# A change to a kernel

A Trainium2 kernel in Tile. Each change is traced through the code before it is run; then its result is given, and at the end why.

## The inputs

From the reference program:

~~~python
kernel_name = 'mk_macaron_d4_jaxref_r8_ad53f2'
~~~

The reference program's inputs, by name, type and shape:

~~~text
L0_attn_input_data: float32 [1, 2048, 128]
L0_attn_qk: float32 [128, 128]
L0_attn_ov: float32 [128, 128]
L0_ffn_W: float32 [128, 128]
L0_ffn_b: float32 [128]
L0_ffn_V_r: float32 [128, 32]
L0_ffn_C: float32 [128, 32]
L1_attn_a: float32 [32, 64]
L1_attn_b: float32 [32, 64]
L1_attn_c: float32 [32, 64]
L1_ffn_w12: float32 [8, 512, 128]
L1_ffn_w3: float32 [8, 128, 256]
L1_ffn_gate_w: float32 [8, 128]
L2_attn_Wq: float32 [128, 128]
L2_attn_bq: float32 [128]
L2_attn_Wk: float32 [128, 128]
L2_attn_bk: float32 [128]
L2_attn_Wv: float32 [128, 128]
L2_attn_bv: float32 [128]
L2_attn_Wo: float32 [128, 128]
L2_attn_bo: float32 [128]
L2_ffn_w_gate: int32 [384, 128]
L2_ffn_w_up: int32 [384, 128]
L2_ffn_w_down: int32 [128, 384]
L3_attn_Wq: float32 [128, 128]
L3_attn_bq: float32 [128]
L3_attn_Wk: float32 [128, 128]
L3_attn_bk: float32 [128]
L3_attn_Wv: float32 [128, 128]
L3_attn_bv: float32 [128]
L3_attn_Wo: float32 [128, 128]
L3_attn_bo: float32 [128]
L3_ffn_q_w: float32 [128, 128]
L3_ffn_k_w: float32 [128, 128]
L3_ffn_v_w: float32 [128, 128]
L3_ffn_out_w: float32 [128, 128]
L3_ffn_gate_w: float32 [128, 128]
L3_ffn_gate_b: float32 [128]
L3_ffn_scale_w: float32 [16, 8]
L3_ffn_n1_g: float32 [128]
L3_ffn_n1_b: float32 [128]
L3_ffn_n2_g: float32 [128]
L3_ffn_n2_b: float32 [128]
L3_ffn_moe_gate_w: float32 [128, 8]
L3_ffn_moe_gate_b: float32 [8]
L3_ffn_w1: float32 [8, 128, 256]
L3_ffn_b1: float32 [8, 256]
L3_ffn_ln_g: float32 [8, 256]
L3_ffn_ln_b: float32 [8, 256]
L3_ffn_w2: float32 [8, 256, 128]
L3_ffn_b2: float32 [8, 128]
L3_ffn_res_scale: float32 [8]
~~~

## The kernel

This version passes the check below. Parts that the changes do not touch are left out, as marked.

~~~python
import math
from contextlib import ExitStack
import numpy as np
import concourse.bass as bass
import concourse.tile as tile
from concourse import mybir
from concourse._compat import with_exitstack
from concourse.masks import make_identity
F32 = mybir.dt.float32
F32R = mybir.dt.float32r
I32 = mybir.dt.int32
U32 = mybir.dt.uint32
# ... lines 13 to 17 left out
P = 128
S = 2048
D = 128
NT = S // P
CW = 512
NC = S // CW
TC = CW // P
E = 8
NH = 16
HD = 8
NG = 4
NEG = -1.0e30
NK = 32
KD = 64
NP = NK // 2
KLEN = 2304
KPAD = P - 1
XT = (S - 1) // P
WTN = 516
@with_exitstack
# ... lines 38 to 48 stand in the diff
        loads[turn["load"] % 3].dma_start(out=t, in_=src)
        turn["load"] += 1
        return t
    def evac(dst, src):
        if turn["evac"] % 2:
            nc.scalar.copy(dst, src)
        else:
            nc.vector.tensor_copy(dst, src)
        turn["evac"] += 1
# ... lines 58 to 63 left out
    def transpose(dst, src):
        pin(nc.tensor.transpose(dst, src, ident))
# ... lines 66 to 93 left out
    before = const.tile([P, P], F32, name="before")
# ... lines 95 to 99 left out
    iota_xi = const.tile([P, XT], I32, name="iota_xi")
    nc.gpsimd.iota(iota_xi, pattern=[[1, XT]], base=0, channel_multiplier=0)
    iota_x = const.tile([P, XT], F32, name="iota_x")
# ... lines 103 to 111 left out
    for c in range(NC):
# ... lines 113 to 131 left out
    def layernorm_chunk(src, dst, c):
        stats = small.tile([P, TC, 6], F32, tag="ln_stats", name="ln_stats")
        mv = small.tile([P, TC, 2], F32, tag="ln_mv", name="ln_mv")
        for t in range(TC):
            nc.vector.bn_stats(stats[:, t, :], src[:, c * TC + t, :])
            nc.vector.bn_aggr(mv[:, t, :], stats[:, t, :])
        rstd = inv_sqrt(small, mv[:, :, 1], [P, TC], "ln")
        for t in range(TC):
            nc.vector.tensor_scalar(
                dst[:, c * TC + t, :], src[:, c * TC + t, :],
                mv[:, t, 0:1], rstd[:, t : t + 1], ALU.subtract, ALU.mult,
            )
    def layernorm(src, dst):
        for c in range(NC):
            layernorm_chunk(src, dst, c)
    def transposed(psum, src, dst):
        for c in range(NC):
            ps = psum.tile([P, CW], F32, tag="tp", name="tp")
            for t in range(TC):
                nc.tensor.transpose(ps[:, t * P : (t + 1) * P], src[:, c * TC + t, :], ident)
            evac(dst[:, c * CW : (c + 1) * CW], ps)
    def normed(psum, want_natural=False):
        xn = act.tile([P, NT, D], F32, tag="xn", name="xn")
        layernorm(x, xn)
        xnT = act.tile([P, S], F32, tag="xnT", name="xnT")
        transposed(psum, xn, xnT)
        return xn, xnT
    def bias_rows(dst, row, n):
        mm(dst, ones[0:1, :], row.unsqueeze(1).to_broadcast([1, n, row.shape[1]]), stop=False)
# ... lines 161 to 163 left out
    def project_to_x(psum, lhsT, weight, row, scale):
        for c in range(NC):
            ps = psum.tile([P, TC, D], F32, tag="tp", name="proj")
# ... lines 167 to 173 left out
    def top2(pool, logits):
        NT = logits.shape[1]
# ... lines 176 to 179 left out
        def wide(v):
            return v.unsqueeze(2).to_broadcast([P, NT, E])
        idx = iota.unsqueeze(1).to_broadcast([P, NT, E])
        idx8 = iota8.unsqueeze(1).to_broadcast([P, NT, E])
# ... lines 184 to 192 left out
        rest = t3("rest")
        nc.vector.scalar_tensor_tensor(rest, oh1, NEG, logits, ALU.mult, ALU.add)
        m2, i2, oh2 = first_max(rest, "2")
# ... lines 196 to 203 left out
    def l0_ffn(w):
        with tc.tile_pool(name="l0f_ps", bufs=2, space=PSUM) as psum:
            _, xnT = normed(psum)
            project_to_x(psum, xnT, w["weff"], w["l0_b"], 0.5)
    def l0_weights(pool):
        w = {n: load(pool, n) for n in ("l0_WT", "l0_VT", "l0_CT", "l0_b", "qk", "ov")}
        with tc.tile_pool(name="l0w_ps", bufs=1, space=PSUM) as psum:
            ps = psum.tile([P, D], F32, name="weff_ps")
            mm(ps, w["l0_VT"], w["l0_CT"])
            w["weff"] = pool.tile([P, D], F32, name="weff")
            nc.vector.tensor_tensor(w["weff"], ps, w["l0_WT"], ALU.add)
        return w
    def l0_attn(w):
        scale = 1.0 / math.sqrt(D)
        half = S // 2
        with ExitStack() as es:
            sb1 = es.enter_context(tc.tile_pool(name="l0a1", bufs=1))
            sb = es.enter_context(tc.tile_pool(name="l0a", bufs=2))
            zT = sb1.tile([P, S], F32, name="zT")
            v = sb1.tile([P, NT, D], F32, name="v")
            with tc.tile_pool(name="l0a_pre", bufs=2, space=PSUM) as psum:
                _, xnT = normed(psum)
                for c in range(NC):
                    ps = psum.tile([P, CW], F32, tag="tp", name="z_ps")
                    mm(ps, w["qk"], xnT[:, c * CW : (c + 1) * CW])
                    evac(zT[:, c * CW : (c + 1) * CW], ps)
                    pv = psum.tile([P, TC, D], F32, tag="pv", name="v_ps")
                    for t in range(TC):
                        i = c * TC + t
                        mm(pv[:, t, :], xnT[:, i * P : (i + 1) * P], w["ov"])
                    evac(v[:, c * TC : (c + 1) * TC, :], pv)
            ps_s = es.enter_context(tc.tile_pool(name="l0a_s", bufs=3, space=PSUM))
            ps_1 = es.enter_context(tc.tile_pool(name="l0a_1", bufs=1, space=PSUM))
            for i in range(NT):
                n = (i + 1) * P
                nh = (n + half - 1) // half
                pr = sb.tile([P, S], F32, tag="pr", name="pr")
                mx = small.tile([P, 2], F32, tag="a_mx", name="a_mx")
                den = small.tile([P, 2], F32, tag="a_den", name="a_den")
                parts = []
                for h in range(nh):
                    wd = min(half, n - h * half)
                    sc = ps_s.tile([P, half], F32, tag="sc", name="sc")
                    for k0 in range(0, wd, CW):
                        kw = min(CW, wd - k0)
                        mm(sc[:, k0 : k0 + kw], zT[:, i * P : (i + 1) * P],
                           xnT[:, h * half + k0 : h * half + k0 + kw])
# ... lines 251 to 255 left out
                    parts.append((sc, wd))
# ... lines 257 to 259 left out
                for h, (sc, wd) in enumerate(parts):
# ... lines 261 to 267 left out
                prT = sb.tile([P, S], F32, tag="prT", name="prT")
                for k0 in range(0, i + 1, TC):
# ... lines 270 to 275 left out
                    evac(prT[:, k0 * P : (k0 + kn) * P], pt[:, : kn * P])
# ... lines 277 to 280 left out
    def krylov(kd):
        with ExitStack() as es:
            sb = es.enter_context(tc.tile_pool(name="kr", bufs=1))
# ... lines 284 to 286 left out
            shift, aT, bT, cT = (load(sb, n) for n in ("shift", "aT", "bT", "cT"))
            blk = sb.tile([P, P], F32, name="blk")
            nc.vector.memset(blk, 0.0)
            nc.vector.memset(blk[0:KD, 0:KD], 1.0)
            nc.vector.memset(blk[KD:P, KD:P], 1.0)
# ... lines 292 to 307 left out
            nc.vector.tensor_copy(A, shift.unsqueeze(1).to_broadcast([P, NP, P]))
            nc.vector.tensor_copy(A[0:KD, :, KD - 1], an[0:KD, :])
            nc.vector.tensor_copy(A[KD:P, :, P - 1], an[KD:P, :])
            AT = mats.tile([P, NP, P], F32, tag="AT", name="AT")
            for q in range(0, NP, TC):
# ... lines 313 to 315 left out
                evac(AT[:, q : q + TC, :], ps)
            L = sb.tile([P, NP, KD], F32, name="L")
            nc.vector.tensor_copy(L[:, :, 0], cT)
            NR = S // KD
            R = sb.tile([P, NP, NR], F32, name="R")
            nc.vector.tensor_copy(R[:, :, 0], bT)
            def grow(vecs, mat, n):
# ... lines 323 to 325 left out
                evac(vecs[:, :, n : 2 * n], ps)
            def squared(lhsT, rhs, tag):
                new = mats.tile([P, NP, P], F32, tag=tag, name=tag)
                for q in range(0, NP, TC):
# ... lines 330 to 332 left out
                    evac(new[:, q : q + TC, :], ps)
                return new
            power = 1
            while True:
                if power < KD:
                    grow(L, A, power)
                else:
                    grow(R, AT, power // KD)
                power *= 2
                if power == S:
                    break
                A2 = squared(AT, A, "A") if 2 * power < S else None
                AT = squared(A, AT, "AT")
                A = A2
            Rb = sb.tile([P, NP, KD], F32, name="Rb")
            nc.vector.memset(Rb, 0.0)
            nc.vector.tensor_copy(Rb[0:KD, :, 0:NR], R[0:KD, :, :])
            nc.vector.tensor_copy(Rb[KD:P, :, NR : 2 * NR], R[KD:P, :, :])
            kk = sb.tile([P, NP // 2, KD], F32, name="kk")
            ps = ps_m.tile([P, NP // 2, KD], F32, tag="km", name="kk_ps")
            for p in range(NP):
                r0 = (p % 2) * KD
                mm(ps[r0 : r0 + KD, p // 2, :], Rb[:, p, :], L[:, p, :])
            nc.vector.tensor_copy(kk, ps)
            zero = sb.tile([NK, KPAD], F32, name="zero")
            nc.vector.memset(zero, 0.0)
            nc.sync.dma_start(out=kd[:, 0:KPAD], in_=zero)
            rows = kd.rearrange("(q s) m -> s q m", s=4)
            for s in range(4):
                nc.sync.dma_start(
                    out=rows[s][:, KPAD : KPAD + S].rearrange("q (j i) -> j q i", i=KD),
                    in_=kk[s * NR : (s + 1) * NR, :, :],
                )
    def l1_conv(kd):
        HP = 8
        DH = D // NK
        with ExitStack() as es:
            sb1 = es.enter_context(tc.tile_pool(name="cv1", bufs=1))
            sb = es.enter_context(tc.tile_pool(name="cv", bufs=4))
            psum = es.enter_context(tc.tile_pool(name="cv_ps", bufs=2, space=PSUM))
            xn = act.tile([P, NT, D], F32, tag="xn", name="xn")
            layernorm(x, xn)
            rev = sb1.tile([P, NT, D], F32, name="rev")
            for c in range(NC):
                ps = psum.tile([P, TC, D], F32, tag="rv", name="rev_ps")
                mm(ps, anti, xn[:, c * TC : (c + 1) * TC, :])
                evac(rev[:, c * TC : (c + 1) * TC, :], ps)
            for hg in range(NK // HP):
                py = psum.tile([P, NT, HP * DH], F32, tag="py", name="py")
                for hh in range(HP):
                    h = hg * HP + hh
                    tz = sb.tile([P, S], F32, tag="tz", name="tz")
                    loads[h % 2].dma_start(
                        out=tz,
                        in_=bass.AP(tensor=kd.tensor, offset=kd.offset + h * KLEN, ap=[[1, P], [1, S]]),
# ... lines 388 to 394 left out
    def l1_ffn(w):
        HB = 2
        with ExitStack() as es:
            sb1 = es.enter_context(tc.tile_pool(name="m1", bufs=1))
            sb = es.enter_context(tc.tile_pool(name="m", bufs=3))
            psum = es.enter_context(tc.tile_pool(name="m_ps", bufs=2, space=PSUM))
            _, xnT = normed(psum)
            pl = psum.tile([P, NT, E], F32, tag="tp", name="pl")
            for i in range(NT):
                mm(pl[:, i, :], xnT[:, i * P : (i + 1) * P], w["l1_gT"])
            logits = sb1.tile([P, NT, E], F32, name="logits")
            nc.vector.tensor_copy(logits, pl)
            (p1, _, oh1), (p2, _, oh2) = top2(sb1, logits)
            gate = sb1.tile([P, NT, E], F32, name="gate")
            g2 = sb1.tile([P, NT, E], F32, name="g2")
            nc.vector.tensor_tensor(gate, oh1, p1.unsqueeze(2).to_broadcast([P, NT, E]), ALU.mult)
            nc.vector.tensor_tensor(g2, oh2, p2.unsqueeze(2).to_broadcast([P, NT, E]), ALU.mult)
            nc.vector.tensor_tensor(gate, gate, g2, ALU.add)
            nc.vector.tensor_scalar_mul(gate, gate, 0.5)
            for c in range(NC):
                xc = xnT[:, c * CW : (c + 1) * CW]
                for e in range(E):
                    hid = sb.tile([P, HB, CW], F32, tag="hid", name="hid")
                    for hb in range(HB):
                        p_1 = psum.tile([P, CW], F32, tag="h1", name="h1")
                        p_2 = psum.tile([P, CW], F32, tag="h2", name="h2")
                        mm(p_1, w["l1_w12T"][:, e, hb * P : (hb + 1) * P], xc)
                        mm(p_2, w["l1_w12T"][:, e, (HB + hb) * P : (HB + hb + 1) * P], xc)
# ... lines 423 to 425 left out
                    for t in range(TC):
                        for hb in range(HB):
                            mm(po[:, t, :], hid[:, hb, t * P : (t + 1) * P], w["l1_w3T"][:, e, hb, :],
# ... lines 429 to 434 left out
    def l2_weights(pool):
        w = {}
        with tc.tile_pool(name="l2i", bufs=1) as tmp:
            for n in ("l2_wgT", "l2_wuT", "l2_wdT"):
                wi = load(tmp, n, dtype=I32)
                w[n] = pool.tile(list(wi.shape), F32, tag=n, name=n)
                nc.vector.tensor_copy(w[n], wi)
                nc.vector.tensor_scalar_mul(w[n], w[n], float(np.float32(1.0 / 127.0)))
        return w
    def l2_ffn(w):
        HB = 3
        with ExitStack() as es:
            sb = es.enter_context(tc.tile_pool(name="f2", bufs=2))
            psum = es.enter_context(tc.tile_pool(name="f2_ps", bufs=2, space=PSUM))
            _, xnT = normed(psum)
            for c in range(NC):
                xc = xnT[:, c * CW : (c + 1) * CW]
                hid = sb.tile([P, HB, CW], F32, tag="hid", name="hid")
                for hb in range(HB):
                    pg = psum.tile([P, CW], F32, tag="pg", name="pg")
                    pu = psum.tile([P, CW], F32, tag="pu", name="pu")
                    mm(pg, w["l2_wgT"][:, hb * P : (hb + 1) * P], xc)
                    mm(pu, w["l2_wuT"][:, hb * P : (hb + 1) * P], xc)
                    nc.scalar.activation(hid[:, hb, :], pg, AF.Silu)
                    nc.vector.tensor_tensor(hid[:, hb, :], hid[:, hb, :], pu, ALU.mult)
                po = psum.tile([P, TC, D], F32, tag="po", name="po")
                for t in range(TC):
                    for hb in range(HB):
                        mm(po[:, t, :], hid[:, hb, t * P : (t + 1) * P], w["l2_wdT"][:, hb, :],
                           start=hb == 0, stop=hb == HB - 1)
                add_to_x(c, po, 0.5)
    def split_rows(pool, tag):
        hi = pool.tile([P, CW], F32R, tag=tag + "_hi", name=tag + "_hi")
        lo = pool.tile([P, CW], F32R, tag=tag + "_lo", name=tag + "_lo")
        return hi, lo
    def heads_attention(es, psum, project, v_of, causal, exp_scale, finish):
# ... lines 471 to 522 stand in the diff
        def score(u, t, kc, p):
            qc, g = u
            qp, mx = queries[u]
            diag = causal and kc == qc
            wd = (t + 1) * P if diag else CW
            sc = ps_s.tile([P, 2, CW], F32, tag="sc", name="sn")
            for j in range(2):
                r = slice(j * KD, (j + 1) * KD)
                mm(sc[:, j, :wd], qp[r, p, t * P : (t + 1) * P],
                   kp[r, 2 * g + p, kc * CW : kc * CW + wd])
            if diag:
                nc.vector.tensor_tensor(
                    sc[:, :, wd - P : wd], sc[:, :, wd - P : wd],
                    mask_qk.unsqueeze(1).to_broadcast([P, 2, P]), ALU.add,
                )
            nc.vector.tensor_reduce(mx[:, t, 2 * p : 2 * p + 2, kc], sc[:, :, :wd], AX.X, ALU.max)
        def maxima(u):
            qc, g = u
            qp, mx = queries[u]
            nk = qc + 1 if causal else NC
            m = small.tile([P, TC, 4], F32, tag="h_m", name="h_m")
            nc.vector.tensor_reduce(m, mx[:, :, :, :nk], AX.X, ALU.max, negate=True)
# ... lines 545 to 550 left out
            pt = psum.tile([8, CW], F32, tag="tp", name="mt_ps")
# ... lines 552 to 556 left out
            nc.scalar.copy(mT, pt)
            for s in range(4):
                r = (s % 2) * KD + KR
                nc.sync.dma_start(
                    out=qp[r : r + 2, s // 2, :].bitcast(F32), in_=mT[2 * s : 2 * s + 2, :].bitcast(F32)
# ... lines 562 to 564 left out
        def weight(u, kb, p):
            qc, g = u
            qp, _ = queries[u]
            diag = causal and kb >= qc * TC
            off = (kb - qc * TC) * P if diag else 0
            tiles = []
            for j in range(2):
                sc = psum.tile([P, CW], F32, tag="tp", name="st")
                r = slice(j * KD, (j + 1) * KD)
                mm(sc[:, off:], kp[r, 2 * g + p, kb * P : (kb + 1) * P], qp[r, p, off:])
                tiles.append(sc)
            for sc in tiles:
# ... lines 577 to 582 left out
                weighted.setdefault((u, kb), []).append(pr)
        def accumulate(u, kb):
            qc, g = u
            nkb = (qc + 1) * TC if causal else NT
            off = (kb - qc * TC) * P if causal and kb >= qc * TC else 0
# ... lines 588 to 590 left out
            for s, pr in enumerate(weighted.pop((u, kb))):
                v0 = (4 * g + s) * HV
                mm(av[s * 32 : (s + 1) * 32, off:], va_flat[:, kb, v0 : v0 + 32],
# ... lines 594 to 596 left out
        def close(u):
            qc, g = u
            if g == 0:
                contexts[qc] = sp.tile([P, TC, D], F32, tag="ctx_c", name="ctx_c")
            ot = small.tile([P, CW], F32, tag="h_ot", name="h_ot")
            nc.scalar.copy(ot, outs.pop(u))
            yield 1
            pt = psum.tile([P, TC, P], F32, tag="tp", name="ot_ps")
# ... lines 605 to 608 left out
            nc.vector.reciprocal(rd, pt4[:, :, :, HD])
            nc.vector.tensor_tensor(
                contexts[qc][:, :, g * 32 : (g + 1) * 32].rearrange("p t (s d) -> p t s d", d=HD),
                pt4[:, :, :, 0:HD], rd.unsqueeze(3).to_broadcast([P, TC, 4, HD]), ALU.mult,
            )
            if g == NG - 1:
                yield 1
                ctx_c = contexts.pop(qc)
                ps = psum.tile([P, CW], F32, tag="tp", name="ctx_tp")
                for t in range(TC):
                    transpose(ps[:, t * P : (t + 1) * P], ctx_c[:, t, :])
                ctxT = sp.tile([P, CW], F32, tag="ctxT", name="ctxT")
# ... lines 621 to 631 stand in the diff
        ready = {}
        last = None
        def run(tasks):
            for _, task in tasks:
                after = next(task, None)
# ... lines 637 to 643 stand in the diff
            w = weights[nw] if nw < len(weights) else None
            if w and ready.get(w[0], n + 1) > n:
                w = None
            if s and units.index(s[0]) > units.index(weights[nw][0]) + 2:
                s = None
            if s and s[1:] == (0, 0):
                k = units.index(s[0]) + 1
                if k < len(units):
                    begin(units[k])
# ... lines 653 to 667 left out
            if s and (ns == len(scores) or scores[ns][0] != s[0]):
# ... lines 669 to 672 left out
    def rope_attention(pre, wp, causal):
        with ExitStack() as es:
            sb1 = es.enter_context(tc.tile_pool(name=pre + "1", bufs=1))
            sb = es.enter_context(tc.tile_pool(name=pre + "2", bufs=2))
            psum = es.enter_context(tc.tile_pool(name=pre + "_ps", bufs=3, space=PSUM))
# ... lines 678 to 689 stand in the diff
                halves = []
                for half, name in (("A", "cos"), ("B", "sin")):
                    ps = psum.tile([P, CW], F32, tag="tp", name="pj")
# ... lines 693 to 699 stand in the diff
                nc.gpsimd.tensor_tensor(halves[0], halves[0], halves[1], ALU.add)
                nc.scalar.copy(hi, halves[0])
                nc.gpsimd.tensor_tensor(lo, halves[0], hi.bitcast(F32), ALU.subtract)
            def v_of(c):
                ps = psum.tile([P, TC, D], F32, tag="tp", name="v_ps")
                bias_rows(ps, wp[pre + "_bv"], TC)
                for t in range(TC):
                    i = c * TC + t
                    mm(ps[:, t, :], xnT[:, i * P : (i + 1) * P], wp[pre + "_v"],
# ... lines 709 to 712 left out
                ps = psum.tile([P, TC, D], F32, tag="tp", name="proj")
# ... lines 714 to 718 left out
            heads_attention(es, psum, project, v_of, causal, 1.0 / math.sqrt(HD), finish)
    def rope_weights(pool, pre):
        names = ("qA", "qB", "kA", "kB", "bcol", "v", "bv", "o", "bo")
        return {f"{pre}_{n}": load(pool, f"{pre}_{n}") for n in names}
    def l3_block(w):
        with ExitStack() as blk:
            keep = blk.enter_context(tc.tile_pool(name="b3", bufs=1))
            y = keep.tile([P, NT, D], F32, name="y")
            with ExitStack() as es:
                sb1 = es.enter_context(tc.tile_pool(name="b3a", bufs=1))
                sb = es.enter_context(tc.tile_pool(name="b3b", bufs=2))
                psum = es.enter_context(tc.tile_pool(name="b3_ps", bufs=3, space=PSUM))
                src, srcT = normed(psum)
                def project(which, c, hi, lo):
                    ps = psum.tile([P, CW], F32, tag="tp", name=which + "_ps")
                    mm(ps, w["b3_" + which], srcT[:, c * CW : (c + 1) * CW])
                    full = sb.tile([P, CW], F32, tag="full", name="full")
                    nc.vector.tensor_copy(full, ps)
                    if which == "q":
                        ps = psum.tile([P, CW], F32, tag="tp", name="t_ps")
                        mm(ps, w["b3_sw"], full)
                        sg = sb.tile([P, CW], F32, tag="sg", name="sg")
                        nc.scalar.activation(sg, ps, AF.Tanh, scale=0.5)
                        nc.vector.scalar_tensor_tensor(full, sg, 1.0, full, ALU.add, ALU.mult)
                    nc.scalar.copy(hi, full)
                    nc.gpsimd.tensor_tensor(lo, full, hi.bitcast(F32), ALU.subtract)
                def v_of(c):
                    ps = psum.tile([P, TC, D], F32, tag="tp", name="v_ps")
# ... lines 747 to 750 left out
                def finish(c, ctxT):
                    ps = psum.tile([P, CW], F32, tag="tp", name="g_ps")
# ... lines 753 to 758 left out
                    ps = psum.tile([P, TC, D], F32, tag="tp", name="o_ps")
                    for t in range(TC):
                        mm(ps[:, t, :], sg[:, t * P : (t + 1) * P], w["b3_o"])
                    ts_ = slice(c * TC, (c + 1) * TC)
                    nc.vector.tensor_tensor(y[:, ts_, :], src[:, ts_, :], ps, ALU.add)
                heads_attention(es, psum, project, v_of, False, 1.0 / math.sqrt(HD), finish)
            routed_experts(w, y)
    def routed_experts(w, y):
        with ExitStack() as es:
            sb1 = es.enter_context(tc.tile_pool(name="b3c", bufs=1))
            sb = es.enter_context(tc.tile_pool(name="b3d", bufs=2))
            fetch = es.enter_context(tc.tile_pool(name="b3f", bufs=6))
            psum = es.enter_context(tc.tile_pool(name="b3e_ps", bufs=4, space=PSUM))
            ps_h = es.enter_context(tc.tile_pool(name="b3h_ps", bufs=3, space=PSUM))
            ps_o = es.enter_context(tc.tile_pool(name="b3o_ps", bufs=1, space=PSUM))
            F = 256
            FB = F // P
            def bc(row, n):
                return row.unsqueeze(1).to_broadcast([P, n, row.shape[1]])
# ... lines 778 to 784 stand in the diff
            rw = sb1.tile([P, NT], F32, name="rw")
# ... lines 786 to 794 stand in the diff
                layernorm_chunk(y, xx, c)
                nc.vector.tensor_tensor(xc, xc, bc(w["b3_n1g"], TC), ALU.mult)
                nc.vector.tensor_tensor(xc, xc, bc(w["b3_n1b"], TC), ALU.add)
                ps = psum.tile([P, CW], F32, tag="tp", name="xx_tp")
                for t in range(TC):
                    transpose(ps[:, t * P : (t + 1) * P], xx[:, c * TC + t, :])
                xT = sb.tile([P, CW], F32, tag="xT", name="xT")
                nc.scalar.copy(xT, ps)
# ... lines 803 to 808 left out
                wsum = sb.tile([P, TC], F32, tag="wsum", name="wsum")
                nc.vector.tensor_tensor(wsum, p1, p2, ALU.add)
                nc.vector.tensor_tensor(chosen[:, ts_], i1, i2, ALU.max)
                nc.vector.tensor_tensor(oh[:, ts_, :], col(chosen[:, ts_]), bc(iota, TC), ALU.is_equal)
                pr = psum.tile([P, 2, TC, E], F32, tag="tp", name="rank_ps")
                mm(pr[:, 0, :, :], before, oh[:, ts_, :])
                mm(pr[:, 1, :, :], ones, oh[:, ts_, :])
# ... lines 816 to 819 left out
                nc.vector.tensor_tensor(r3, pr[:, 0, :, :], count[:, ts_, :], ALU.add)
                nc.vector.tensor_tensor(r3, r3, oh[:, ts_, :], ALU.mult)
                nc.vector.tensor_reduce(rank[:, ts_], r3, AX.X, ALU.add)
                row = sb.tile([P, TC], F32, tag="row", name="row")
                nc.vector.scalar_tensor_tensor(row, chosen[:, ts_], float(S), rank[:, ts_], ALU.mult, ALU.add)
                row_i = sb.tile([P, TC], U32, tag="row_i", name="row_i")
                nc.vector.tensor_copy(row_i, row)
                for t in range(TC):
                    nc.gpsimd.indirect_dma_start(
                        xg[:, :], bass.IndirectOffsetOnAxis(ap=row_i[:, t : t + 1], axis=0),
                        xx[:, c * TC + t, :], None,
                    )
                r3 = sb.tile([P, TC, E], F32, tag="r3", name="r3")
                nc.vector.tensor_tensor(r3, oh[:, ts_, :], bc(w["b3_rs"], TC), ALU.mult)
# ... lines 834 to 840 stand in the diff
            nc.vector.tensor_scalar(n_i, count[:, NT, :], 1.0, -1.0, ALU.max, ALU.add)
            nc.vector.tensor_single_scalar(n_i, n_i, 7, op=ALU.logical_shift_right)
            extra = small_tile([P, E], "extra")
            nc.vector.tensor_copy(extra, n_i)
            ends = [small_tile([P, 4 + E], f"ends{k}") for k in range(2)]
# ... lines 846 to 848 left out
            for k, sh in enumerate((1, 2, 4)):
# ... lines 850 to 855 left out
            g3 = small_tile([P, XT, E], "g3")
            nc.vector.tensor_tensor(g3, col(iota_x), bc(end, XT), ALU.is_ge)
            te = small_tile([P, XT], "te")
            nc.vector.tensor_reduce(te, g3, AX.X, ALU.add)
            nc.vector.tensor_scalar_min(te, te, float(E - 1))
            w_row = small_tile([P, XT], "w_row")
            nc.vector.tensor_scalar(w_row, te, float(P), pidx, ALU.mult, ALU.add)
            w_row_i = small_tile([P, XT], "w_row_i", U32)
            nc.vector.tensor_copy(w_row_i, w_row)
            nc.vector.tensor_tensor(g3, col(te), bc(iota, XT), ALU.is_equal)
            nc.vector.tensor_tensor(g3, g3, bc(first, XT), ALU.mult)
            x_row = small_tile([P, XT], "x_row")
            nc.vector.tensor_reduce(x_row, g3, AX.X, ALU.add)
            nc.vector.tensor_tensor(x_row, iota_x, x_row, ALU.subtract)
            nc.vector.tensor_scalar(x_row, x_row, 1.0, float(P), ALU.add, ALU.mult)
            nc.vector.scalar_tensor_tensor(x_row, te, float(S), x_row, ALU.mult, ALU.add)
            nc.vector.tensor_scalar(x_row, x_row, pidx, None, ALU.add)
# ... lines 873 to 879 stand in the diff
            j3 = small_tile([P, NT, E], "j3")
            nc.vector.tensor_tensor(j3, oh, bc(jump, NT), ALU.mult)
            slot = small_tile([P, NT], "slot")
            nc.vector.tensor_reduce(slot, j3, AX.X, ALU.add)
            far = small_tile([P, NT], "far")
            nc.vector.tensor_scalar(far, rank, float(P), None, ALU.is_ge)
            nc.vector.tensor_tensor(slot, slot, far, ALU.mult)
            nc.vector.tensor_tensor(slot, slot, rank, ALU.add)
            nc.vector.scalar_tensor_tensor(slot, chosen, float(P), slot, ALU.mult, ALU.add)
# ... lines 889 to 905 stand in the diff
                    else:
                        nc.gpsimd.indirect_dma_start(
                            xt, None, xg[:, :],
                            bass.IndirectOffsetOnAxis(ap=x_row_i[:, s - E : s - E + 1], axis=0),
                        )
# ... lines 911 to 917 left out
                for k in range(n):
                    if k % 2 == 0:
                        phs.append(ps_h.tile([P, 2, F], F32, tag="ph", name="ph"))
                    ph = phs[-1][:, k % 2, :]
                    mm(ph, sels[k], b_1, stop=False)
# ... lines 923 to 925 left out
                    nc.vector.bn_aggr(mv[:, k, :], st)
                rs = inv_sqrt(sb, mv[:, :n, 1], [P, n], "rs")
                hn = sb.tile([P, TC, F], F32, tag="hn", name="hn")
                for k in range(n):
                    nc.vector.tensor_scalar(
# ... lines 931 to 937 stand in the diff
                        transpose(pt[:, k * P : (k + 1) * P], hn[:, k, fb * P : (fb + 1) * P])
                    for k in range(n):
                        g = 2 * F + fb
                        nc.scalar.activation(
                            hT[:, fb, k, :], pt[:, k * P : (k + 1) * P], AF.Gelu,
                            bias=wts[k][:, g + FB : g + FB + 1], scale=wts[k][:, g : g + 1],
                        )
                po = ps_o.tile([P, TC, D], F32, tag="po", name="po")
                for k in range(n):
                    mm(po[:, k, :], sels[k], b_2, stop=False)
                    for fb in range(FB):
                        mm(po[:, k, :], hT[:, fb, k, :], wts[k][:, F + fb * D : F + (fb + 1) * D],
                           start=False, stop=fb == FB - 1)
                og_s = sb.tile([P, TC, D], F32, tag="og_s", name="og_s")
                nc.vector.tensor_copy(og_s[:, :n, :], po[:, :n, :])
                nc.sync.dma_start(
# ... lines 954 to 960 stand in the diff
                        yg[:, t, :], None, og[:, :],
                        bass.IndirectOffsetOnAxis(ap=slot_i[:, i : i + 1], axis=0),
                    )
# ... lines 964 to 975 stand in the diff
        names = ("q", "k", "sw", "v", "g", "gb", "o", "mg")
        w = {f"b3_{n}": load(pool, f"b3_{n}") for n in names}
        nc.vector.tensor_scalar_mul(w["b3_gb"], w["b3_gb"], 0.5)
        for n in ("n1g", "n1b", "n2g", "n2b", "rs", "mgb"):
            row = a[f"b3_{n}"]
            w[f"b3_{n}"] = load(pool, f"b3_{n}", src=row.partition_broadcast(P))
        for n in ("n2g", "n2b"):
            nc.vector.tensor_scalar_mul(w[f"b3_{n}"], w[f"b3_{n}"], 0.5)
        with tc.tile_pool(name="b3bias", bufs=1) as tmp:
            for n in ("b1", "b2"):
                full = load(tmp, f"b3_{n}")
                t = pool.tile([2 * E, full.shape[1]], F32R, tag=f"b3_{n}s", name=f"b3_{n}s")
                lo = tmp.tile(list(full.shape), F32R, tag=f"lo_{n}", name=f"lo_{n}")
                nc.scalar.copy(t[0:E, :], full)
                nc.vector.tensor_tensor(lo, full, t[0:E, :].bitcast(F32), ALU.subtract)
                nc.sync.dma_start(out=t[E : 2 * E, :].bitcast(F32), in_=lo.bitcast(F32))
                w[f"b3_{n}s"] = t
        return w
    kd = dram.tile([NK, KLEN], F32, name="kd")
    xg = dram.tile([E * S, D], F32, name="xg")
    og = dram.tile([(E + XT) * P, D], F32, name="og")
    with tc.tile_pool(name="zero", bufs=1) as tmp:
        zero = tmp.tile([P, 2048], F32, name="zero")
        nc.vector.memset(zero, 0.0)
        for k in range(E):
# ... lines 1001 to 1027 stand in the diff
    for c in range(NC):
        loads[c % 2].dma_start(
            out=out[c * CW : (c + 1) * CW, :].rearrange("(t p) d -> p t d", p=P),
            in_=x[:, c * TC : (c + 1) * TC, :],
        )
def _ordered(w, order):
    w = np.asarray(w)
    return w.reshape(*w.shape[:-1], NH, HD)[..., order].reshape(w.shape)
def _rope_tables(ang):
    half = HD // 2
    cos = np.empty((NH, HD, S), np.float32)
    sin = np.empty((NH, HD, S), np.float32)
    cos[:, :half], cos[:, half:] = np.cos(ang).T, np.cos(ang).T
    sin[:, :half], sin[:, half:] = -np.sin(ang).T, np.sin(ang).T
    return cos.reshape(D, S), sin.reshape(D, S)
def _layout(i):
    f = np.float32
    half = HD // 2
    same = list(range(HD))
# ... lines 1047 to 1049 left out
    pos = np.arange(S, dtype=f)[:, None]
    inv2 = f(1.0) / f(10000.0) ** (np.arange(half, dtype=f) / f(half))
    inv3 = f(10000.0) ** (-np.arange(0, HD, 2, dtype=f) / f(HD))
    shift = np.zeros((P, P), f)
    for r in range(P):
        if r % KD:
            shift[r, r - 1] = 1.0
    r = {
        "x": i["L0_attn_input_data"].reshape(S, D),
# ... lines 1059 to 1065 left out
        "l1_gT": i["L1_ffn_gate_w"].T,
        "l1_w12T": i["L1_ffn_w12"].transpose(2, 0, 1),
        "l1_w3T": i["L1_ffn_w3"].reshape(E, D, 2, P).transpose(3, 0, 2, 1),
# ... lines 1069 to 1073 left out
    for pre, nm, t, oa, ob in (
        ("l2", "L2_attn", False, same, swap), ("l3", "L3_attn", True, odd_a, odd_b),
# ... lines 1076 to 1085 left out
    sw = np.zeros((NH, HD, NH, HD), f)
    for h in range(NH):
# ... lines 1088 to 1105 left out
def kernel(**inputs):
# ... lines 1107 to 1114 left out
    out = nc.dram_tensor("out_0", (S, D), F32, kind="ExternalOutput").ap()
# ... lines 1116 to 1118 left out
    return np.asarray(r.results[0]["out_0"]).reshape(1, S, D)
~~~

## The check

Each version is built for the chip and then run in the instruction-level simulator with its race detector on. The run must end, and the outputs must be finite and agree with the reference within bounds. A version can fail by a data race, a semaphore race, a deadlock, NaN or inf, wrong values, a read of memory that it has not written, or a refusal by the build. The simulator fills memory that was never written with NaN and refuses most reads of bytes that still belong to an earlier tile. Tile gives a tile its slot at its first write; tiles of one tag take their slots in the order in which the code first writes them, while other ready work may be reordered; a deadlock over slots is found when the kernel is built. The race detector takes semaphore waits and drains, with what follows from them, as order. Queue order serves between TensorE's matmuls and transposes, except in the row-tile case below; on another engine it does not order a compute instruction's write after an earlier compute instruction's read, whatever the distance. It also counts as data races, when nothing orders them, two engines on one PSUM bank and 32-partition quadrant, reads included; two matmuls from different row tiles of one tiling mode into one bank and quadrant; and two Pool instructions in which different Q7 cores both read or both write the same 16 partitions, the cores being counted from each operand's start partition. A wait on an engine's compute instruction covers its earlier compute instructions. Most reads of SBUF or PSUM bytes last written under another tensor's name are refused, padding included.

## Change 1, to the kernel above

~~~diff
--- before.py
+++ after.py
@@ -38,11 +38,11 @@
 def tile_macaron(ctx: ExitStack, tc: tile.TileContext, a: dict, out: bass.AP):
     nc = tc.nc
     const = ctx.enter_context(tc.tile_pool(name="const", bufs=1))
-    act = ctx.enter_context(tc.tile_pool(name="act", bufs=1))
+    act = None
     small = ctx.enter_context(tc.tile_pool(name="small", bufs=2))
     dram = ctx.enter_context(tc.tile_pool(name="dram", bufs=1, space=DRAM))
     loads = [nc.sync, nc.scalar, nc.gpsimd]
-    turn = {"load": 0, "evac": 0}
+    turn = {"load": 0, "evac": 0, "q": 0}
     def load(pool, name, dtype=F32, src=None):
         src = a[name] if src is None else src
         t = pool.tile(list(src.shape), dtype, tag="w_" + name, name="w_" + name)
@@ -471,52 +471,42 @@
         NPAIR = NH // 2
         KR = 4 * HD
         HV = HD + 1
-        kpool = es.enter_context(tc.tile_pool(name="hk", bufs=1))
-        qpool = es.enter_context(tc.tile_pool(name="hq", bufs=4))
         pp = es.enter_context(tc.tile_pool(name="pp", bufs=11))
         sp = es.enter_context(tc.tile_pool(name="hsp", bufs=2))
-        hv = es.enter_context(tc.tile_pool(name="hv", bufs=1))
         ps_s = es.enter_context(tc.tile_pool(name="hs", bufs=2, space=PSUM))
         ps_o = es.enter_context(tc.tile_pool(name="ho", bufs=1, space=PSUM))
-        kp = kpool.tile([P, NPAIR, S], F32R, name="kp")
-        for p in range(NPAIR):
+        va = va_flat[:, :, 0 : NH * HV].rearrange("p t (h r) -> p t h r", r=HV)
+        def send(which, c):
+            hi, lo = split_rows(sp, "sp")
+            project(which, c, hi, lo)
+            parts = (hi, lo, lo, hi) if which == "q" else (hi, lo)
+            d = (dq if which == "q" else dk)[c]
+            for n, src in enumerate(parts):
+                nc.sync.dma_start(out=d[:, n * HD : (n + 1) * HD, :], in_=src.bitcast(F32))
+        def rows_of(d, j):
+            return d.rearrange("(p j) r w -> j r p w", j=2)[j]
+        for c in range(NC):
+            send("k", c)
             for j in range(2):
-                r = j * KD + KR
-                nc.gpsimd.memset(kp[r : r + KD - KR, p, :].bitcast(F32), 0.0)
-                nc.gpsimd.memset(kp[r : r + 2, p, :].bitcast(F32), 1.0)
-        va_flat = hv.tile([P, NT, NH * HV + 32], F32, name="va")
-        nc.gpsimd.memset(va_flat, 1.0)
-        va = va_flat[:, :, 0 : NH * HV].rearrange("p t (h r) -> p t h r", r=HV)
-        q_parts, k_parts = [], []
-        for c in range(NC):
-            for parts, which in ((k_parts, "k"), (q_parts, "q")):
-                hi, lo = split_rows(sp, "sp")
-                project(which, c, hi, lo)
-                d = dram.tile([NH, 4, HD, CW], F32, tag=f"hd_{which}{c}", name=f"hd_{which}{c}")
-                for n in range(4):
-                    src = (hi, lo)[n // 2 if which == "q" else n % 2]
-                    nc.sync.dma_start(out=d[:, n, :, :], in_=src.bitcast(F32))
-                parts.append(d)
+                for n in range(2):
+                    r = j * KD + n * 2 * HD
+                    nc.sync.dma_start(
+                        out=kp[r : r + 2 * HD, :, c * CW : (c + 1) * CW].bitcast(F32), in_=rows_of(dk[c], j)
+                    )
+            if c == 0:
+                send("q", 0)
             pv = v_of(c)
             evac(va[:, c * TC : (c + 1) * TC, :, 0:HD], pv.rearrange("p t (h d) -> p t h d", d=HD))
-        def rows_of(d, j):
-            return d.rearrange("(p j) n d w -> j (n d) p w", j=2)[j]
-        for c in range(NC):
-            for j in range(2):
-                nc.sync.dma_start(
-                    out=kp[j * KD : j * KD + KR, :, c * CW : (c + 1) * CW].bitcast(F32),
-                    in_=rows_of(k_parts[c], j),
-                )
         units = [(qc, g) for qc in range(NC) for g in range(NG)]
         queries = {}
         def begin(u):
             qc, g = u
-            qp = qpool.tile([P, 2, CW], F32R, tag="qp", name="qp")
+            qp = qps[turn["q"] % len(qps)]
+            turn["q"] += 1
             for j in range(2):
-                nc.gpsimd.memset(qp[j * KD + KR : (j + 1) * KD, :, :].bitcast(F32), 0.0)
                 nc.sync.dma_start(
-                    out=qp[j * KD : j * KD + KR, :, :].bitcast(F32),
-                    in_=rows_of(q_parts[qc], j)[:, 2 * g : 2 * g + 2, :],
+                    out=qp[j * KD : j * KD + KR + 2, :, :].bitcast(F32),
+                    in_=rows_of(dq[qc], j)[:, 2 * g : 2 * g + 2, :],
                 )
             mx = small.tile([P, TC, 4, NC], F32, tag="h_mx", name="h_mx")
             queries[u] = qp, mx
@@ -621,11 +611,17 @@
                 nc.scalar.copy(ctxT, ps)
                 yield 1
                 yield from finish(qc, ctxT)
+        begin(units[0])
+        for c in range(1, NC):
+            send("q", c)
         scores, weights = [], []
         for u in units:
             nk = u[0] + 1 if causal else NC
             nkb = (u[0] + 1) * TC if causal else NT
-            scores += [(u, t, kc) for t in range(TC) for kc in range(nk)]
+            if u == units[0]:
+                scores += [(u, t, kc) for kc in range(nk) for t in range(TC)]
+            else:
+                scores += [(u, t, kc) for t in range(TC) for kc in range(nk)]
             weights += [(u, kb) for kb in range(nkb)]
         LAG = 4
         waiting = []
@@ -637,7 +633,6 @@
                 if after is not None:
                     waiting.append((n + after, task))
         order["pinned"] = True
-        begin(units[0])
         n = ns = nw = 0
         while nw < len(weights) or last or waiting:
             s = scores[ns] if ns < len(scores) else None
@@ -678,12 +673,13 @@
             _, xnT = normed(psum)
             cols = wp[pre + "_bcol"]
             tables = {}
-            def table(name, c):
-                if (name, c) not in tables:
+            def table(name, which, c):
+                key = (name, which if c else "k", c)
+                if key not in tables:
                     t = sb.tile([P, CW], F32, tag=name, name=name)
                     nc.scalar.dma_start(out=t, in_=a[f"{pre}_{name}"][:, c * CW : (c + 1) * CW])
-                    tables[name, c] = t
-                return tables[name, c]
+                    tables[key] = t
+                return tables[key]
             def project(which, c, hi, lo):
                 sl = slice(c * CW, (c + 1) * CW)
                 n = 0 if which == "q" else 2
@@ -693,7 +689,7 @@
                     mm(ps, wp[f"{pre}_{which}{half}"], xnT[:, sl])
                     t = sb.tile([P, CW], F32, tag="rot", name="rot")
                     nc.vector.scalar_tensor_tensor(
-                        t, ps, cols[:, n : n + 1], table(name, c), ALU.add, ALU.mult
+                        t, ps, cols[:, n : n + 1], table(name, which, c), ALU.add, ALU.mult
                     )
                     halves.append(t)
                     n += 1
@@ -778,7 +774,6 @@
             def col(v, n=E):
                 return v.unsqueeze(2).to_broadcast([P, v.shape[1], n])
             xx = act.tile([P, NT, D], F32, tag="xn", name="xx")
-            u = sb1.tile([P, NT, D], F32, name="u")
             rank = sb1.tile([P, NT], F32, name="rank")
             chosen = sb1.tile([P, NT], F32, name="chosen")
             oh = sb1.tile([P, NT, E], F32, name="oh")
@@ -786,9 +781,7 @@
             count = sb1.tile([P, NT + 1, E], F32, name="count")
             nc.vector.memset(count[:, 0, :], 0.0)
             sel_1 = sb1.tile([2 * E, E + XT], F32, name="sel_1")
-            sel = sb1.tile([2 * E, E + XT, P], F32R, name="sel")
             nc.vector.tensor_scalar(sel_1[:, :E], iota[0 : 2 * E, :], pidx8[0 : 2 * E, :], None, ALU.is_equal)
-            nc.scalar.copy(sel[:, :E, :], sel_1[:, :E].unsqueeze(2).to_broadcast([2 * E, E, P]))
             for c in range(NC):
                 ts_ = slice(c * TC, (c + 1) * TC)
                 xc = xx[:, ts_, :]
@@ -834,7 +827,7 @@
                 nc.vector.tensor_reduce(rw[:, ts_], r3, AX.X, ALU.add)
                 nc.vector.tensor_tensor(rw[:, ts_], rw[:, ts_], wsum, ALU.mult)
                 nc.vector.tensor_scalar_add(wsum, wsum, 1.0)
-                nc.vector.tensor_tensor(u[:, ts_, :], xc, col(wsum, D), ALU.mult)
+                nc.vector.tensor_tensor(xc, xc, col(wsum, D), ALU.mult)
             def small_tile(shape, name, dtype=F32):
                 return sb1.tile(shape, dtype, name=name)
             n_i = small_tile([P, E], "n_i", I32)
@@ -873,7 +866,6 @@
             x_row_i = small_tile([P, XT], "x_row_i", U32)
             nc.vector.tensor_copy(x_row_i, x_row)
             nc.vector.tensor_scalar(sel_1[:, E:], te[0 : 2 * E, :], pidx8[0 : 2 * E, :], None, ALU.is_equal)
-            nc.scalar.copy(sel[:, E:, :], sel_1[:, E:].unsqueeze(2).to_broadcast([2 * E, XT, P]))
             jump = small_tile([P, E], "jump")
             nc.vector.tensor_scalar(jump, first, float(P), float(E * P - P), ALU.mult, ALU.add)
             nc.vector.scalar_tensor_tensor(jump, iota, -float(P), jump, ALU.mult, ALU.add)
@@ -889,17 +881,22 @@
             slot_i = small_tile([P, NT], "slot_i", U32)
             nc.vector.tensor_copy(slot_i, slot)
             b_1, b_2 = w["b3_b1s"], w["b3_b2s"]
+            hTs = act.tile([P, 2, FB, TC, P], F32, tag="xnT", name="hT")
             for s0 in range(0, E + XT, TC):
                 n = min(TC, E + XT - s0)
                 wts, sels, phs = [], [], []
                 mv = sb.tile([P, TC, 2], F32, tag="mv", name="mv")
+                sel = sb.tile([2 * E, TC, P], F32R, tag="sel", name="sel")
+                nc.scalar.copy(
+                    sel[:, :n, :], sel_1[:, s0 : s0 + n].unsqueeze(2).to_broadcast([2 * E, n, P])
+                )
                 pt = psum.tile([P, CW], F32, tag="tp", name="g_tp")
                 for k in range(n):
                     s = s0 + k
                     xt = fetch.tile([P, D], F32, tag="xt", name="xt")
                     wt = fetch.tile([P, WTN], F32, tag="wt", name="wt")
                     wts.append(wt)
-                    sels.append(sel[:, s, :])
+                    sels.append(sel[:, k, :])
                     if s < E:
                         loads[s % 2].dma_start(out=wt, in_=a["b3_wt"][s * P : (s + 1) * P, :])
                         loads[s % 2].dma_start(out=xt, in_=xg[s * S : s * S + P, :])
@@ -931,7 +928,7 @@
                         hn[:, k, :], phs[k // 2][:, k % 2, :], mv[:, k, 0:1], rs[:, k : k + 1],
                         ALU.subtract, ALU.mult,
                     )
-                hT = sb.tile([P, FB, TC, P], F32, tag="hT", name="hT")
+                hT = hTs[:, s0 // TC % 2, :, :, :]
                 for fb in range(FB):
                     pt = psum.tile([P, CW], F32, tag="tp", name="h_tp")
                     for k in range(n):
@@ -954,7 +951,7 @@
                     out=og[s0 * P : (s0 + n) * P, :].rearrange("(k p) d -> p k d", p=P), in_=og_s[:, :n, :]
                 )
             for c in range(NC):
-                yg = fetch.tile([P, TC, D], F32, tag="yg", name="yg", bufs=4)
+                yg = fetch.tile([P, TC, D], F32, tag="yg", name="yg", bufs=3)
                 for t in range(TC):
                     i = c * TC + t
                     nc.gpsimd.indirect_dma_start(
@@ -964,12 +961,12 @@
                 for t in range(TC):
                     i = c * TC + t
                     nc.vector.scalar_tensor_tensor(
-                        y[:, i, :], yg[:, t, :], rw[:, i : i + 1], u[:, i, :], ALU.mult, ALU.add
+                        y[:, i, :], yg[:, t, :], rw[:, i : i + 1], xx[:, i, :], ALU.mult, ALU.add
                     )
                 xs = x[:, c * TC : (c + 1) * TC, :]
                 nc.vector.tensor_tensor(xs, xs, bc(w["b3_n2b"], TC), ALU.add)
-                layernorm_chunk(y, u, c)
-                z = u[:, c * TC : (c + 1) * TC, :]
+                layernorm_chunk(y, y, c)
+                z = y[:, c * TC : (c + 1) * TC, :]
                 nc.vector.tensor_tensor(z, z, bc(w["b3_n2g"], TC), ALU.mult)
                 nc.vector.tensor_tensor(xs, xs, z, ALU.add)
     def l3_weights(pool):
@@ -1001,27 +998,58 @@
             loads[k % 2].dma_start(
                 out=xg[k * S : (k + 1) * S, :].rearrange("(p r) d -> p (r d)", p=P), in_=zero
             )
+    rest = dram.tile([KD, CW], F32, name="rest")
+    dk = [dram.tile([NH, 2 * HD, CW], F32, name=f"dk{c}") for c in range(NC)]
+    dq = [dram.tile([NH, 4 * HD + 2, CW], F32, name=f"dq{c}") for c in range(NC)]
+    with tc.tile_pool(name="zero2", bufs=1) as tmp:
+        zero = tmp.tile([KD, 2, CW], F32, name="zero2")
+        nc.vector.memset(zero, 0.0)
+        for c in range(NC):
+            nc.sync.dma_start(out=dq[c][:, 4 * HD :, :], in_=zero[0:NH, :, :])
+        nc.vector.memset(zero[0:2, 0, :], 1.0)
+        nc.sync.dma_start(out=rest, in_=zero[:, 0, :])
+    def head_buffers(pool):
+        kp = pool.tile([P, NH // 2, S], F32R, name="kp")
+        va_flat = pool.tile([P, NT, NH * (HD + 1) + 32], F32, name="va")
+        qps = [pool.tile([P, 2, CW], F32R, name=f"qp{k}") for k in range(4)]
+        n = KD - 4 * HD
+        for j in range(2):
+            r = slice(j * KD + 4 * HD, (j + 1) * KD)
+            for c in range(NC):
+                nc.sync.dma_start(
+                    out=kp[r, :, c * CW : (c + 1) * CW].bitcast(F32),
+                    in_=rest[0:n, :].unsqueeze(1).to_broadcast([n, NH // 2, CW]),
+                )
+            for qp in qps:
+                nc.sync.dma_start(
+                    out=qp[r, :, :].bitcast(F32), in_=rest[2 : n + 2, :].unsqueeze(1).to_broadcast([n, 2, CW])
+                )
+        nc.gpsimd.memset(va_flat, 1.0)
+        return kp, va_flat, qps
     w3p = ctx.enter_context(tc.tile_pool(name="w3p", bufs=1))
-    with tc.tile_pool(name="w2p", bufs=1) as w2p:
-        with tc.tile_pool(name="w1p", bufs=1) as w1p:
-            krylov(kd)
-            w1 = l0_weights(w1p)
-            for n in ("l1_gT", "l1_w12T", "l1_w3T"):
-                w1[n] = load(w1p, n)
-            w2 = l2_weights(w2p)
-            w2.update(rope_weights(w2p, "l2"))
-            w3 = l3_weights(w3p)
+    w2p = ctx.enter_context(tc.tile_pool(name="w2p", bufs=1))
+    with tc.tile_pool(name="w1p", bufs=1) as w1p:
+        w1 = l0_weights(w1p)
+        for n in ("l1_gT", "l1_w12T", "l1_w3T"):
+            w1[n] = load(w1p, n)
+        w2 = l2_weights(w2p)
+        w2.update(rope_weights(w2p, "l2"))
+        w3 = l3_weights(w3p)
+        w3.update(rope_weights(w3p, "l3"))
+        krylov(kd)
+        with tc.tile_pool(name="act1", bufs=1) as act:
             l0_ffn(w1)
             l0_attn(w1)
             l0_ffn(w1)
             l1_ffn(w1)
             l1_conv(kd)
             l1_ffn(w1)
-        l2_ffn(w2)
-        rope_attention("l2", w2, False)
-        l2_ffn(w2)
-    w3r = ctx.enter_context(tc.tile_pool(name="w3r", bufs=1))
-    w3.update(rope_weights(w3r, "l3"))
+    heads = ctx.enter_context(tc.tile_pool(name="heads", bufs=1))
+    kp, va_flat, qps = head_buffers(heads)
+    act = ctx.enter_context(tc.tile_pool(name="act2", bufs=1))
+    l2_ffn(w2)
+    rope_attention("l2", w2, False)
+    l2_ffn(w2)
     l3_block(w3)
     rope_attention("l3", w3, True)
     l3_block(w3)
~~~

### Trace

1. Hunks in order.
 - `act` becomes `None`, and `turn` gains `"q"`.
 - `heads_attention` loses `kpool`, `qpool`, `hv` and their memsets. It now uses outer `kp`, `va_flat`, `qps` and DRAM tiles `dk`, `dq`.
 - `begin` rotates over `qps`. `begin(units[0])` moves ahead of the q sends 1..3, and unit 0 scores run kc-outer.
 - `table` is keyed by `which` for c > 0.
 - `routed_experts` drops `u`, makes `sel` per group, puts `hT` in act tag `xnT`, cuts `yg` to 3 buffers, and normalises `y` in place.
 - At top level come `rest`, `dk`, `dq`, `zero2` and `head_buffers`. `krylov` runs after the weight loads, `w2p` stays open, and act pools `act1` and `act2` appear.

2. Is `act` ever None at a use? `krylov`, `l0_weights` and `l2_weights` show no `act` in their printed lines. `l0_ffn` runs inside `as act`, and `l2_ffn` after `act = ctx.enter_context(...)`. Both bind the same enclosing local that the nested functions read. `heads_attention` no longer assigns `kp` or `va_flat`, so they resolve to the outer names bound before the first call. Pools nest last in, first out: w3p, w2p, w1p/act1, then heads, act2.

3. Do q and k rows still pair up? The old q was hi,hi,lo,lo and the old k hi,lo,hi,lo. The new q is `(hi, lo, lo, hi)`. The new k rows are `(hi, lo)` copied at `r = j * KD + n * 2 * HD`, which is 0 and 16 (64 and 80 for j=1), giving hi,lo,hi,lo. The products are hi·hi, lo·lo, lo·hi, hi·lo: the same four.
 Shapes: `rows_of(dk[c], j)` is [16, 8, 512] against kp rows of 16, 8 pairs and 512 columns. In `send`, `d[:, n*8:(n+1)*8, :]` is [16,8,512], taking 128 partitions of 512.

4. Who writes kp rows 32..63 of each half? `head_buffers` copies `rest[0:32]`, four chunks of 512 columns. `rest` comes from `zero[:, 0, :]` after `memset(zero[0:2, 0, :], 1.0)`, so rows 0 and 1 are one and the rest zero. That equals the removed pair of memsets. The broadcast source [32,8,512] only repeats a source, and no destination element is named twice. The 1.0 memset comes after DMAs reading `zero[0:NH]`; both touch one tile, so the framework orders the write after those reads.

5. And the query tiles? `qp` rows 34..63 come from `rest[4:34]`, all zero (`rest[2:34]` covers rows 32..63). Rows 0..33 are reloaded by each `begin` from `dq` (34 rows). Rows 32 and 33 of `dq` are the zeros from `zero[0:NH, :, :]`, [16,2,512], and `send("q")` writes rows 0..31 only. `maxima` later overwrites `qp` rows 32 and 33, and the next `begin` on that buffer zeroes them again. Every row has a writer under its own name.

6. Can a `qp` be overwritten too early? The gate permits scores up to the weight unit plus 2, and `begin` reaches plus 3. Units w..w+3 occupy four buffers. At u=4, buffer 0 is reloaded after unit 0's matmuls in program order. As these are whole tiles with tracked accesses, the DMA gets waits on the matmuls. All such edges point backward in code, so no cycle forms. Across attention calls the counter advances 16 per call and ends back at 0.

7. DRAM reuse: `dq[c]` and `dk[c]` are rewritten in the second, third and fourth attention. They are pool tiles, so a write after the earlier loads is tracked. A same-queue position would not suffice, since the Trainium skill on DMA says two DMAs on one queue are not ordered and only the completion semaphore serves. Here that wait is emitted from the tile dependency, as it is between `send` and the kp load.

8. `va_flat` is set to 1.0 once. Later writes touch `0:HD` of each 9-wide group, so column 8 and the 32 pad columns stay one. The largest slice is 135..167, below 176. Rewrites by a later attention wait for the earlier `av` matmuls through tracking of the tile.

9. Table slots: k0 makes cos/sin key ("k",0), and q0 maps to that same key. k1 takes slot 1, and k2 takes slot 0 after q0's read. k3, q1, q2, q3 follow in turn. Nothing reads an old key after its slot is reclaimed, because q c>0 has its own key. Two buffers suffice without a cycle.

10. Score order: unit 0 yields (0,0),(1,0),(2,0),(3,0),(0,1)... The test `s[1:] == (0, 0)` hits once, at the first. The unit-end test compares only `[0]`. `mx[:, t, ..., kc]` still receives all t and kc. In the causal case nk=1.

11. Experts. `xc` is scaled in place after the indirect DMAs that read `xx[:, c*TC+t, :]`. Is that a read overtaken by a write? Both name the tile `xx`, so the VectorE write carries a wait for the DMAs. The transposes into `xT` also precede it. `rw` uses `wsum` before the +1, as before. Later `xx[:, i, :]` stands for the old `u`: same value.

12. `sel` for s0=0,4 reads `sel_1` columns 0..7, and from s0=8 columns 8..22, all written before the loop. The last group has n=3, and `sel[:, :3]` is written and `sels` 0..2 read. Two slots, with the last use in the same trip, close it.
 `hTs` holds 2·2·4·128·4 = 8192 B, equal to `xnT`. Its index `s0 // TC % 2` goes 0,1,0,1,0,1. Only k<n is read, and each of those was written by the Gelu activation. Its slot frees after srcT's last matmul, which precedes it.

13. `layernorm_chunk(y, y, c)`: stats for all four rows precede the `tensor_scalar`, whose input and output are identical patterns, so no partial overlap arises. `z` reads `y`, and `y` is not needed afterwards. `yg` with 3 buffers serves four chunks by rotation.

14. Space, the costliest part. heads is 65536 + 11264 + 16384 = 93184 B, and act2 is 16384 B. The first now persists through `routed_experts`, as does w2p (roughly 9 KiB); the act pool already did before the change. Against that, `u` 8 KiB, `sel` 11.5 down to 4 KiB, `hT` 8 KiB and one `yg` 2 KiB go. A rough total there: const and small about 22 KiB, weights about 20, heads 91, act2 16, `y` 8, b3c about 5, b3d about 24, fetch about 21: near 207 KiB of about 208. Tiles in left-out lines (`const`, `small`, `top2`, lines 803 to 819) decide the last KiB, so the exact sum cannot be formed. Attention comes out near 203 KiB, with pp 22 and sp 16. `krylov` runs without act or heads and has ample room.

15. Weighing. No value, ordering or unwritten-read fault was found. The riskiest new access is the `qp` rows 32 and 33 reload, closed by `in_=rows_of(dq[qc], j)[...]` with the zeros from `zero2`. The remaining doubt is a build refusal for space in `routed_experts`. The forecast is a pass, with that doubt kept.

Verdict before the run: it passes the check (chance of passing: 78 in 100).

### Result

The version passed the check. It also gave the right result on a Trainium2 chip.

## Why change 1 passed

A near version deadlocked:

~~~text
DeadlockException: Deadlock detected!
Tile cos_5781 (needed by I-5782, InstDMACopy from kernel.py::679) is waiting for a slot of tag 'cos' (without tag= or offset=, a tile's tag is its name) of pool 'l22' (bufs=2); all of that tag's slots are held by cos_5721, cos_5751.
Tile sin_5787 (needed by I-5788, InstDMACopy from kernel.py::679) is waiting for a slot of tag 'sin' (without tag= or offset=, a tile's tag is its name) of pool 'l22' (bufs=2); all of that tag's slots are held by sin_5727, sin_5757.
Tile pj_5815 (needed by I-5816, InstMatmult from kernel.py::63) is waiting for a slot of tag 'tp' of pool 'l2_ps' (bufs=3); all of that tag's slots are held by pj_5778, pj_5784, pj_5811.
[cut]
~~~

From that version to this one:

~~~diff
--- before.py
+++ after.py
@@ -674,10 +674,11 @@
             cols = wp[pre + "_bcol"]
             tables = {}
-            def table(name, c):
-                if (name, c) not in tables:
+            def table(name, which, c):
+                key = (name, which if c else "k", c)
+                if key not in tables:
                     t = sb.tile([P, CW], F32, tag=name, name=name)
                     nc.scalar.dma_start(out=t, in_=a[f"{pre}_{name}"][:, c * CW : (c + 1) * CW])
-                    tables[name, c] = t
-                return tables[name, c]
+                    tables[key] = t
+                return tables[key]
             def project(which, c, hi, lo):
                 sl = slice(c * CW, (c + 1) * CW)
@@ -689,5 +690,5 @@
                     t = sb.tile([P, CW], F32, tag="rot", name="rot")
                     nc.vector.scalar_tensor_tensor(
-                        t, ps, cols[:, n : n + 1], table(name, c), ALU.add, ALU.mult
+                        t, ps, cols[:, n : n + 1], table(name, which, c), ALU.add, ALU.mult
                     )
                     halves.append(t)
~~~

The easiest place to break was the rotation of the rope tables. The new order sends k0, q0, k1, k2, k3, then q1, q2, q3, while `cos` and `sin` have two slots each. `key = (name, which if c else "k", c)` gives each later q chunk its own reload. Each tag then makes seven tiles: the shared chunk 0, k1, k2, k3, q1, q2, q3. Each one's readers all come before the write of the tile two places later.

The near version keyed by `(name, c)`. The table of chunk 1 then stayed live until q1, and that of chunk 2 until q2, both behind k3, which needs a third slot. The message fits: `cos_5781` waits while `cos_5721` and `cos_5751` hold both slots. The equal spacing of the ids points to chunks 3, 1 and 2, which is likely, as the message does not name chunks. Chunk 0 was free after q0. The waiting `pj_5815` is likely a consequence, since k3's projections cannot be consumed without their tables and so keep their `tp` slots.

The deciding rule is stated by the check and the message: a tile takes its slot at its first write, in code order within a tag, and a full tag waits for a release. The near version was refused while building, so no program reached a chip.

The trace in hindsight. Step 9 decided it: "k2 takes slot 0 after q0's read", and "q c>0 has its own key". Recounted, that is seven tiles per tag through two slots, and it is the place where the near version deadlocked.

Step 14 rested on left-out tiles and rough estimates; the pass settles that the space suffices. Its byte figures for `heads` (93184) and `act2` (16384) recount correctly. Step 6 argued the absence of a cycle over `qps` from backward edges, and the pass confirms that no deadlock arose there. Step 7's reliance on tracked DRAM dependencies held in the simulator, and the chip run gave the right result.

To carry over. When a change moves the second user of a cached tile behind later allocations of the same tag, list that tag's first writes and last reads in code order and count the tiles live at once against `bufs`. A cache key that forces a reload shortens those lifetimes.
